# A change to a kernel

A Trainium2 kernel in raw Bass. Each change is traced through the code before it is run; then its result is given, and at the end why.

## The inputs

From the reference program:

~~~python
kernel_name = 'mk_decoder_preln_d4_seqx_r8_e7a077'
~~~

The reference program's inputs, by name, type and shape:

~~~text
x: float32 [8, 256, 128]
ctx_1024: float32 [8, 256, 128]
mask_Bx1xSxS2_ff0: float32 [8, 1, 256, 256]
L0_attn_w_attn: float32 [384, 128]
L0_attn_b_attn: float32 [384]
L0_attn_la_attn: float32 [32, 128]
L0_attn_lb_attn: float32 [384, 32]
L0_attn_w_proj: float32 [128, 128]
L0_attn_b_proj: float32 [128]
L0_attn_la_proj: float32 [32, 128]
L0_attn_lb_proj: float32 [128, 32]
L0_xattn_Wq: float32 [128, 128]
L0_xattn_bq: float32 [128]
L0_xattn_Wk: float32 [128, 128]
L0_xattn_bk: float32 [128]
L0_xattn_Wv: float32 [128, 128]
L0_xattn_bv: float32 [128]
L0_xattn_Wo: float32 [128, 128]
L0_xattn_bo: float32 [128]
L0_ffn_w_gate: int32 [384, 128]
L0_ffn_w_up: int32 [384, 128]
L0_ffn_w_down: int32 [128, 384]
L1_attn_Wq: float32 [128, 128]
L1_attn_Wk: float32 [128, 128]
L1_attn_Wv: float32 [128, 128]
L1_attn_Wo: float32 [128, 128]
L1_xattn_Wgq: float32 [64, 128]
L1_xattn_bgq: float32 [64]
L1_xattn_Wgk: float32 [64, 128]
L1_xattn_bgk: float32 [64]
L1_xattn_w_gate: float32 []
L1_xattn_b_gate: float32 []
L1_xattn_Wh: float32 [128, 128]
L1_xattn_bh: float32 [128]
L1_ffn_gate_w: float32 [8, 128]
L1_ffn_w1: float32 [8, 128, 512]
L1_ffn_w2: float32 [8, 512, 128]
L2_attn_Wq: float32 [128, 128]
L2_attn_Wk: float32 [128, 128]
L2_attn_Wv: float32 [128, 128]
L2_attn_Wo: float32 [128, 128]
L2_xattn_Wq: float32 [128, 128]
L2_xattn_Wk: float32 [128, 128]
L2_xattn_Wv: float32 [128, 128]
L2_ffn_gate_w: float32 [16, 128]
L2_ffn_w1: float32 [16, 128, 256]
L2_ffn_w2: float32 [16, 256, 128]
L3_xattn_wo_w: float32 [128, 128]
L3_xattn_wo_b: float32 [128]
L3_ffn_router_w: float32 [8, 128]
L3_ffn_expert_gate: float32 [8, 128, 256]
L3_ffn_expert_up: float32 [8, 128, 256]
L3_ffn_expert_down: float32 [8, 256, 128]
L3_ffn_shared_gate: float32 [128, 256]
L3_ffn_shared_up: float32 [128, 256]
L3_ffn_shared_down: float32 [256, 128]
~~~

## The kernel

This version passes the check below. Parts that the changes do not touch are left out, as marked.

~~~python
from contextlib import ExitStack
import numpy as np
import concourse.bass as bass
from concourse import mybir
F32 = mybir.dt.float32
BF16 = mybir.dt.bfloat16
I32 = mybir.dt.int32
ALU = mybir.AluOpType
ACT = mybir.ActivationFunctionType
AX = mybir.AxisListType
P = 128
B, S, D = 8, 256, 128
TPB = S // P
NT = B * TPB
H, HD = 16, 8
# ... lines 16 to 19 left out
class Count:
    def __init__(self, sem, n):
        self.sem, self.n = sem, n
    def credit(self, eng):
        eng.sem_inc(self.sem, self.n)
    def now(self, b, k):
        return b * self.n + (self.n + k)
    def before(self, b, k):
        return b * self.n + k
class Chain:
    def __init__(self, eng, count):
        self.eng, self.count, self.k, self.b = eng, count, 0, 0
    def batch(self, b):
        self.b, self.k = b, 0
    def step(self, ins):
        ins.then_inc(self.count.sem, 1)
        self.k += 1
        self.eng.wait_ge(self.count.sem, self.count.now(self.b, self.k))
    def done(self):
        assert self.k == self.count.n, (self.k, self.count.n)
# ... lines 40 to 51 left out
class Mem:
    def __init__(self, nc, ctx):
        def sb(name, shape, dt=F32):
            return ctx.enter_context(nc.sbuf_tensor(name, shape, dt))
# ... lines 56 to 64 left out
        self.ident = sb("ident", [P, P])
# ... lines 66 to 69 left out
    def settle(self, eng):
        eng.sem_inc(self.settled, 1)
# ... lines 72 to 81 left out
def normalize(nc, mem, dve, chain, b, h):
    mean = mem.mv[:, bass.ds(b * TPB, TPB), 0:1].to_broadcast([P, TPB, D])
    rstd = mem.rstd[:, bass.ds(b * TPB, TPB)].unsqueeze(2).to_broadcast([P, TPB, D])
    chain.step(nc.vector.tensor_tensor(h[:], tile2(mem.x, b), mean, ALU.subtract))
    return nc.vector.tensor_tensor(h[:], h[:], rstd, ALU.mult)
def take_stats(nc, mem, dve, chain, b):
    for t in range(TPB):
        chain.step(nc.vector.bn_stats(mem.stats[:, t, :], mem.x[:, bass.ds(b * TPB + t, 1), :]))
        mem.settle(dve)
# ... lines 91 to 96 stand in the diff
          "L2_xattn_Wq", "L2_xattn_Wk", "L2_xattn_Wv"]
BIASES = {"L0_attn_b_attn": 0, "L0_attn_b_proj": 3, "L0_xattn_bq": 4, "L0_xattn_bk": 5, "L0_xattn_bv": 6,
          "L0_xattn_bo": 7, "L1_xattn_bh": 8, "L3_xattn_wo_b": 9}
RANK = 32
LORA_SCALE = 0.5
HID0 = 384
GN = 64
def load_and_turn(nc, mem, w, dram):
    with ExitStack() as ctx:
        sems = ctx.enter_context(Semaphores(nc))
        def sb(name, shape, dt=F32):
            return ctx.enter_context(nc.sbuf_tensor(name, shape, dt))
        def sem(name):
            return sems(name)
# ... lines 111 to 125 left out
        psum = [ctx.enter_context(nc.psum_tensor(f"turn{i}", [P, P], F32)) for i in range(rings)]
# ... lines 127 to 145 left out
        loads = [
# ... lines 147 to 157 left out
            (w["rope"][:], dram["rope"]),
# ... lines 159 to 171 left out
        with nc.Block() as block:
# ... lines 173 to 181 left out
            def _(pool):
                steps = Chain(pool, Count(built, 0))
                for dst in (mem.ident, mem.identb):
# ... lines 185 to 228 left out
            def _(pe):
                pe.wait_ge(built, 4)
                pe.wait_ge(loaded, 16 * len(loads))
                for i, (src, dst) in enumerate(turns):
# ... lines 233 to 238 left out
                    nc.tensor.transpose(psum[i % rings][0:src.shape[1], 0:r], src, mem.ident[0:r, 0:r]).then_inc(turned, 1)
# ... lines 240 to 244 left out
            def _(act):
                for i, (src, dst) in enumerate(turns):
                    if i % 2 == 0:
                        act.wait_ge(turned, i + 1)
                        nc.scalar.copy(dst, psum[i % rings][0:src.shape[1], 0:src.shape[0]]).then_inc(moved_act, 1)
            @block.vector
            def _(dve):
                steps = Chain(dve, Count(chain, 0))
# ... lines 253 to 267 left out
                for dst, src in ((w["L0_attn_w_attn"][:], lora[:, 0:3 * P]), (w["L0_attn_w_proj"][:], lora[:, 3 * P:4 * P])):
                    steps.step(nc.vector.scalar_tensor_tensor(dst, src, LORA_SCALE, dst, ALU.mult, ALU.add))
# ... lines 270 to 298 left out
def multi_head(nc, mem, w, name, *, wq=None, wq_rot=None, wk=None, wk_rot=None, wv=None, wo, bq=None, bk=None, bv=None,
               bo=None, cross=False, lower=True, mask=None, dram_mask=None, scale=1.0, stick=False, relu=False):
# ... lines 301 to 306 left out
    rope = wq_rot is not None
    with ExitStack() as ctx:
        sems = ctx.enter_context(Semaphores(nc))
        def sb(n, shape, dt=F32):
            return ctx.enter_context(nc.sbuf_tensor(f"{name}_{n}", shape, dt))
        def ps(n):
            return ctx.enter_context(nc.psum_tensor(f"{name}_{n}", [P, 512], F32))
        def count(n, k=1):
            return Count(sems(f"{name}_{n}"), k)
        h, hT = sb("h", [P, TPB, D]), sb("hT", [P, S])
        cT = sb("cT", [P, S]) if cross else hT
        qT = sb("qT", [P, S]) if wq is not None else hT
        kTm, kT = sb("kTm", [P, H, S]), sb("kT", [P, S])
        turned = sb("roped", [P, 4, S]) if rope else None
# ... lines 321 to 324 left out
        rec, y, yT = sb("rec", [P, TPB, H, 1]), sb("y", [P, TPB, D]), sb("yT", [P, S])
        proj = sb("proj", [P, TPB, D]) if relu else None
        if dram_mask is not None:
            mrow, mcol = sb("mrow", [P, TPB, S]), sb("mcol", [P, TPB * S])
            msum, junk = sb("msum", [P, RING, 2 * S]), sb("junk", [P, TPB, S])
        if stick:
            z, soft = w["scores"][:, 0:H * WIDTH].rearrange("p (h n) -> p h n", h=H), sb("softplus", [P, H, WIDTH])
        psT, psQ, psK, psO = ps("psT"), ps("psQ"), ps("psK"), ps("psO")
# ... lines 333 to 340 stand in the diff
        s_mturned, s_nm = count("max_turned"), count("neg_max_ready")
        s_logit, s_prob, s_pv = count("logits_done", H), count("probs_ready", H), count("pv_done", H)
        s_y, s_yturned, s_yT, s_out, s_x = (count("y_ready"), count("y_turned"), count("yT_ready"),
                                            count("out_done"), count("x_done"))
        s_mask, s_mt, s_mcol = count("mask_loaded", 16), count("mask_turned"), count("mask_column_ready")
        s_sum = count("masked_logits", H)
        s_z, s_min, s_act, s_ln = count("z_copied", H), count("z_clamped", QUADS), count("exp_done", QUADS), count("ln_done", QUADS)
        s_soft, s_cut = count("softplus_ready", QUADS), count("softplus_masked", QUADS)
        chain = count("dve_chain", 8 + 3 * rope + relu + (wq is not None and not rope))
        layernorm_scales(nc, mem, name, scales)
        with nc.Block() as block:
            if dram_mask is not None:
                @block.sync
                def _(sp):
                    s_mask.credit(sp)
                    with sp.Fori(0, B) as b:
# ... lines 357 to 360 left out
            def _(pool):
                nc.gpsimd.memset(v[:], 1.0).then_inc(ones_set, 1)
                if cross:
                    s_cT.credit(pool)
                    with pool.Fori(0, B) as b:
                        if wk is not None:
                            pool.wait_ge(s_proj.sem, s_proj.before(b, 1))
                        else:
                            pool.wait_ge(s_k.sem, s_k.before(b, H))
                        mem.settle(pool)
                        nc.gpsimd.tensor_copy(cT[:], mem.ctxT[:, bass.ds(b * S, S)]).then_inc(s_cT.sem, 1)
                if stick:
                    s_cut.credit(pool)
                    with pool.Fori(0, B) as b:
                        for c in range(QUADS):
                            pool.wait_ge(s_soft.sem, s_soft.now(b, c + 1))
                            mem.settle(pool)
# ... lines 378 to 383 left out
            def _(pe):
                for c in (s_mt, s_hturned, s_proj, s_score, s_mturned, s_logit, s_pv, s_yturned, s_out):
                    c.credit(pe)
                def project(dst, lhsT, rhs, bias):
                    last = nc.tensor.matmul(dst, lhsT, rhs, start=True, stop=bias is None)
                    if bias is not None:
                        last = nc.tensor.matmul(dst, bias[0], bias[1], start=False, stop=True)
                    return last
                def column_bias(k):
                    return None if k is None else (mem.bias[0:1, k, :], mem.ones_row[0:1, :])
                def row_bias(k):
                    return None if k is None else (mem.ones_row[0:1, 0:P], mem.bias[0:1, k, :])
# ... lines 396 to 406 left out
                def logits(g):
                    for t in range(TPB):
                        n = S - FIRST[t]
                        at = bank[g % RING][:, AT[t]:AT[t] + n]
                        last = nc.tensor.matmul(at, kTm[:, g, t * P:(t + 1) * P], qT[:, FIRST[t]:S],
                                                start=True, stop=stick, skip_group_check=True)
                        if stick:
# ... lines 414 to 436 left out
                                                stop=True, skip_group_check=True)
                    return last
                def weigh(g):
                    for u in range(TPB):
                        tiles = [t for t in range(TPB) if FIRST[t] <= u * P]
                        for j, t in enumerate(tiles):
                            q0 = AT[t] + u * P - FIRST[t]
# ... lines 444 to 473 stand in the diff
                        mem.settle(pe)
                        for t in range(TPB):
                            for u in range(TPB):
                                last = nc.tensor.transpose(psQ[:, t * S + u * P:t * S + (u + 1) * P],
                                                           mrow[:, u, t * P:(t + 1) * P], mem.ident[:])
                        last.then_inc(s_mt.sem, 1)
                    if wq is not None:
                        pe.wait_ge(s_q.sem, s_q.now(b, 1))
                    else:
                        pe.wait_ge(s_hT.sem, s_hT.now(b, 1))
                    if not stick:
                        for g in range(H):
                            pe.wait_ge(s_max.sem, s_max.now(b, g - RING + 1))
                            pe.wait_ge(s_k.sem, s_k.now(b, g + 1))
                            score(g).then_inc(s_score.sem, 1)
                        pe.wait_ge(s_max.sem, s_max.now(b, H))
                        pe.wait_ge(s_hT.sem, s_hT.now(b, 1))
                        mem.settle(pe)
                        for t in range(TPB):
                            last = nc.tensor.transpose(psT[0:H, t * P:(t + 1) * P], mx[:, t, :], mem.ident[:])
                        last.then_inc(s_mturned.sem, 1)
                        pe.wait_ge(s_nm.sem, s_nm.now(b, 1))
                    else:
                        for g in range(H):
                            pe.wait_ge(s_z.sem, s_z.now(b, g - RING + 1))
                            pe.wait_ge(s_k.sem, s_k.now(b, g + 1))
                            logits(g).then_inc(s_logit.sem, 1)
                    pe.wait_ge(s_v.sem, s_v.now(b, 1))
                    pe.wait_ge(s_y.sem, s_y.before(b, 1))
                    for g in range(H + LAG):
                        if g < H and stick:
                            pe.wait_ge(s_cut.sem, s_cut.now(b, g // 4 + 1))
                            pe.wait_ge(s_z.sem, s_z.now(b, min(H, H - RING + g + 1)))
                            pe.wait_ge(s_prob.sem, s_prob.now(b, g - RING + 1))
                            remains(g).then_inc(s_score.sem, 1)
                        elif g < H:
                            pe.wait_ge(s_prob.sem, s_prob.now(b, g - RING + 1))
                            logits(g).then_inc(s_logit.sem, 1)
                        if g >= LAG:
# ... lines 513 to 543 stand in the diff
                        if stick:
                            act.wait_ge(s_score.sem, s_score.before(b, H))
                        nc.scalar.mul(qT[:], psQ[:, 0:S], scale if stick else 1.0).then_inc(s_q.sem, 1)
                    if stick:
                        for c in range(QUADS):
                            d = soft[:, 4 * c:4 * c + 4, :]
                            act.wait_ge(s_min.sem, s_min.now(b, c + 1))
                            nc.scalar.activation(d, d, ACT.Exp).then_inc(s_act.sem, 1)
                            act.wait_ge(s_act.sem, s_act.now(b, c + 1))
                            nc.scalar.activation(d, d, ACT.Ln, bias=1.0).then_inc(s_ln.sem, 1)
                    if dram_mask is not None:
                        act.wait_ge(s_mt.sem, s_mt.now(b, 1))
                        act.wait_ge(s_sum.sem, s_sum.before(b, H))
                        nc.scalar.copy(mcol[:], psQ[:]).then_inc(s_mcol.sem, 1)
                    for g in range(H):
                        done = s_score if stick else s_sum if dram_mask is not None else s_logit
                        src = bank[g % RING] if dram_mask is None else msum[:, g % RING, :]
                        act.wait_ge(done.sem, done.now(b, g + 1))
                        act.wait_ge(s_pv.sem, s_pv.now(b, g - RING + 1))
# ... lines 563 to 571 stand in the diff
                    c.credit(dve)
# ... lines 573 to 582 stand in the diff
                        dve.wait_ge(s_cT.sem, s_cT.now(b, 1))
                    dve.wait_ge(s_logit.sem, s_logit.before(b, H))
                    if stick:
                        dve.wait_ge(s_score.sem, s_score.before(b, H))
                    keys = psK[:, 0:S] if wq is not None else cT[:]
                    if rope:
                        table = w["rope"][:]
                        steps.step(nc.vector.tensor_tensor(turned[:, 0:2, :], psQ[:].rearrange("p (a s) -> p a s", a=2), table, ALU.mult))
                        steps.step(nc.vector.tensor_tensor(turned[:, 2:4, :], psK[:].rearrange("p (a s) -> p a s", a=2), table, ALU.mult))
                        nc.vector.tensor_tensor(qT[:], turned[:, 0, :], turned[:, 1, :], ALU.add).then_inc(s_q.sem, 1)
                        steps.step(nc.vector.tensor_tensor(turned[:, 2, :], turned[:, 2, :], turned[:, 3, :], ALU.add))
                        keys = turned[:, 2, :]
                    dve.wait_ge(s_pv.sem, s_pv.before(b, H))
                    source = (pair[1] if wq is not None else tile2(mem.ctx, b))
                    if wq is not None:
                        source = source.rearrange("p (t h e) -> p t h e", t=TPB, h=H)
                    else:
                        mem.settle(dve)
                        source = source.rearrange("p t (h e) -> p t h e", h=H)
                    nc.vector.tensor_copy(v[:, :, :, 0:HD], source).then_inc(s_v.sem, 1)
                    if wq is not None and not rope:
                        steps.step(nc.vector.tensor_copy(kT[:], keys))
                        keys = kT[:]
                    for g in range(H):
                        nc.vector.tensor_scalar(kTm[:, g, :], keys, w["rows"][:, g:g + 1], None, ALU.mult).then_inc(s_k.sem, 1)
                    if stick:
                        for c in range(QUADS + 1):
                            if c < QUADS:
                                for g in range(4 * c, 4 * c + 4):
                                    dve.wait_ge(s_logit.sem, s_logit.now(b, g + 1))
# ... lines 613 to 620 left out
                    else:
                        dve.wait_ge(s_mturned.sem, s_mturned.before(b, 1))
                        for g in range(H):
                            dve.wait_ge(s_score.sem, s_score.now(b, g + 1))
                            if dram_mask is not None:
# ... lines 626 to 628 left out
                                mem.settle(dve)
                                for t in range(TPB):
                                    last = nc.vector.tensor_tensor_reduce(out=junk[:, t, :], in0=bank[g % RING][:, t * S:(t + 1) * S],
                                                                          in1=mrow[:, t, :], scale=1.0, scalar=LEAST, op0=ALU.add,
# ... lines 633 to 637 left out
                            last.then_inc(s_max.sem, 1)
                        dve.wait_ge(s_mturned.sem, s_mturned.now(b, 1))
                        steps.step(nc.vector.tensor_scalar(nm[0:H, :], psT[0:H, 0:S], -1.0, None, ALU.mult))
                        nc.vector.scalar_tensor_tensor(nm[32:32 + H, :], psT[0:H, 0:S], -1.0, nm[0:H, :], ALU.mult,
                                                       ALU.subtract).then_inc(s_nm.sem, 1)
                    if dram_mask is not None:
                        dve.wait_ge(s_mcol.sem, s_mcol.now(b, 1))
                        for g in range(H):
# ... lines 646 to 651 stand in the diff
                        steps.step(nc.vector.tensor_scalar(rec[:], O[:, :, :, HD:VW], -1.0, 1.0, ALU.mult, ALU.add))
                        dve.wait_ge(s_yturned.sem, s_yturned.before(b, 1))
                        steps.step(nc.vector.tensor_tensor(side, v[:, :, :, 0:HD], rec[:].to_broadcast([P, TPB, H, HD]), ALU.mult))
                        nc.vector.tensor_tensor(side, side, O[:, :, :, 0:HD], ALU.add).then_inc(s_y.sem, 1)
                    else:
                        steps.step(nc.vector.reciprocal(rec[:], O[:, :, :, HD:VW]))
                        dve.wait_ge(s_yturned.sem, s_yturned.before(b, 1))
# ... lines 659 to 665 stand in the diff
                    nc.vector.tensor_tensor(tile2(mem.x, b), tile2(mem.x, b), add, ALU.add).then_inc(s_x.sem, 1)
# ... lines 667 to 673 stand in the diff
    SC = float(D) ** -0.5
    with ExitStack() as ctx:
        sems = ctx.enter_context(Semaphores(nc))
        def sb(n, shape, dt=F32):
            return ctx.enter_context(nc.sbuf_tensor(f"{name}_{n}", shape, dt))
        def ps(n):
            return ctx.enter_context(nc.psum_tensor(f"{name}_{n}", [P, 512], F32))
        def count(n, k=1):
            return Count(sems(f"{name}_{n}"), k)
        h, hT = sb("h", [P, TPB, D]), sb("hT", [P, S])
        cT = None if dilated else sb("cT", [P, S])
        qT, kT = (sb("qT", [P, S]), sb("kT", [P, S])) if causal else (hT, hT if dilated else cT)
        v = h if dilated else sb("v", [P, TPB, D])
        if gnosis:
            gT, sig, mixed = sb("gT", [GN, 2, S]), sb("tanh", [P, TPB, S]), sb("mixed", [P, TPB, S])
            y, yT = sb("y", [P, TPB, D]), sb("yT", [P, S])
        mx, neg, total, rec = sb("mx", [P, TPB, 1]), sb("neg", [P, TPB]), sb("total", [P, TPB]), sb("rec", [P, TPB])
        e, eT = sb("e", [P, TPB, S]), sb("eT", [P, TPB, S])
        psT, psQ, psV, psS, psG, psE, psO, psY = (ps(n) for n in ("psT", "psQ", "psV", "psS", "psG", "psE", "psO", "psY"))
        scales = sems(f"{name}_scales")
        s_h, s_hturned, s_hT, s_cT, s_vc = (count(n) for n in ("h_ready", "h_turned", "hT_ready", "cT_ready", "v_copied"))
        s_proj, s_kv, s_q = count("projected"), count("v_ready"), count("qk_ready")
        s_score, s_tanh, s_neg, s_exp = count("scores_done"), count("tanh_ready"), count("neg_ready"), count("exp_ready")
        s_eturned, s_eT, s_pv = count("e_turned"), count("eT_ready"), count("pv_done")
        s_y, s_yturned, s_yT, s_out, s_x = (count(n) for n in ("y_ready", "y_turned", "yT_ready", "out_done", "x_done"))
        chain = count("dve_chain", 8 + 2 * gnosis + dilated)
        layernorm_scales(nc, mem, name, scales)
        with nc.Block() as block:
            @block.gpsimd
            def _(pool):
                if not dilated:
                    s_cT.credit(pool)
                    with pool.Fori(0, B) as b:
                        pool.wait_ge(s_score.sem, s_score.before(b, 1))
                        pool.wait_ge(s_proj.sem, s_proj.before(b, 1))
                        mem.settle(pool)
                        nc.gpsimd.tensor_copy(cT[:], mem.ctxT[:, bass.ds(b * S, S)]).then_inc(s_cT.sem, 1)
            @block.tensor
            def _(pe):
                for c in (s_hturned, s_proj, s_score, s_eturned, s_pv, s_yturned, s_out):
                    c.credit(pe)
                with pe.Fori(0, B) as b:
                    pe.wait_ge(s_h.sem, s_h.now(b, 1))
                    pe.wait_ge(s_hT.sem, s_hT.before(b, 1))
                    mem.settle(pe)
                    for t in range(TPB):
                        last = nc.tensor.transpose(psT[:, t * P:(t + 1) * P], h[:, t, :], mem.ident[:])
                    last.then_inc(s_hturned.sem, 1)
                    pe.wait_ge(s_hT.sem, s_hT.now(b, 1))
                    if not dilated:
                        pe.wait_ge(s_cT.sem, s_cT.now(b, 1))
                        pe.wait_ge(s_q.sem, s_q.before(b, 1))
                        pe.wait_ge(s_kv.sem, s_kv.before(b, 1))
                        mem.settle(pe)
                    if gnosis:
                        nc.tensor.matmul(psQ[0:GN, 0:S], w["L1_xattn_Wgq"][:], hT[:], start=True, stop=True)
                        nc.tensor.matmul(psQ[0:GN, S:2 * S], w["L1_xattn_Wgk"][:], cT[:], start=True, stop=True
                                         ).then_inc(s_proj.sem, 1)
                    if causal:
                        nc.tensor.matmul(psQ[:, 0:S], w["L2_xattn_Wq"][:], hT[:], start=True, stop=True)
                        nc.tensor.matmul(psQ[:, S:2 * S], w["L2_xattn_Wk"][:], cT[:], start=True, stop=True)
                        for t in range(TPB):
                            last = nc.tensor.matmul(psV[:, t * P:(t + 1) * P], cT[:, t * P:(t + 1) * P],
                                                    w["L2_xattn_Wv"][:], start=True, stop=True)
                        last.then_inc(s_proj.sem, 1)
                    if not dilated:
                        pe.wait_ge(s_q.sem, s_q.now(b, 1))
                    pe.wait_ge(s_exp.sem, s_exp.before(b, 1))
                    pe.wait_ge(s_neg.sem, s_neg.before(b, 1))
                    mem.settle(pe)
# ... lines 744 to 754 left out
                    if gnosis:
                        pe.wait_ge(s_tanh.sem, s_tanh.before(b, 1))
                        mem.settle(pe)
# ... lines 758 to 763 left out
                    mem.settle(pe)
                    for t in range(TPB):
                        for k in range(KEYS[t] // P):
                            last = nc.tensor.transpose(psE[:, k * S + t * P:k * S + (t + 1) * P], e[:, t, k * P:(k + 1) * P],
                                                       mem.ident[:])
# ... lines 769 to 774 left out
                    else:
                        pe.wait_ge(s_x.sem, s_x.before(b, 1))
                    mem.settle(pe)
# ... lines 778 to 782 left out
                    if gnosis:
                        pe.wait_ge(s_y.sem, s_y.now(b, 1))
                        pe.wait_ge(s_x.sem, s_x.before(b, 1))
                        mem.settle(pe)
                        for t in range(TPB):
                            last = nc.tensor.transpose(psY[:, S + t * P:S + (t + 1) * P], y[:, t, :], mem.ident[:])
                        last.then_inc(s_yturned.sem, 1)
                        pe.wait_ge(s_yT.sem, s_yT.now(b, 1))
                        mem.settle(pe)
                        for t in range(TPB):
                            at = psY[:, t * P:(t + 1) * P]
                            nc.tensor.matmul(at, yT[:, t * P:(t + 1) * P], w["L1_xattn_Wh"][:], start=True, stop=False)
# ... lines 795 to 798 left out
            def _(act):
                mine = (s_hT, s_exp, s_eT) + ((s_q, s_tanh, s_yT) if gnosis else ()) + ((s_q,) if causal else ())
# ... lines 801 to 803 left out
                with act.Fori(0, B) as b:
                    act.wait_ge(s_hturned.sem, s_hturned.now(b, 1))
                    act.wait_ge(s_score.sem, s_score.before(b, 1))
                    nc.scalar.copy(hT[:], psT[:, 0:S]).then_inc(s_hT.sem, 1)
                    if gnosis:
                        act.wait_ge(s_proj.sem, s_proj.now(b, 1))
                        nc.scalar.activation(gT[:, 0, :], psQ[0:GN, 0:S], ACT.Tanh, bias=w["bgq"][:])
                        nc.scalar.activation(gT[:, 1, :], psQ[0:GN, S:2 * S], ACT.Tanh, bias=w["bgk"][:]).then_inc(s_q.sem, 1)
# ... lines 812 to 815 left out
                    if causal:
                        act.wait_ge(s_proj.sem, s_proj.now(b, 1))
                        nc.scalar.copy(qT[:], psQ[:, 0:S])
                        nc.scalar.copy(kT[:], psQ[:, S:2 * S]).then_inc(s_q.sem, 1)
                    act.wait_ge(s_neg.sem, s_neg.now(b, 1))
                    act.wait_ge(s_eturned.sem, s_eturned.before(b, 1))
                    act.wait_ge(s_x.sem, s_x.before(b, 1))
# ... lines 823 to 829 left out
                    if causal:
                        nc.scalar.copy(eT[:, 0, :], psE[:, 0:S])
                        nc.scalar.copy(eT[:, 1, P:S], psE[:, S + P:2 * S]).then_inc(s_eT.sem, 1)
                    else:
                        nc.scalar.copy(eT[:], psE[:].rearrange("p (k q) -> p k q", k=TPB)).then_inc(s_eT.sem, 1)
                    if gnosis:
                        act.wait_ge(s_yturned.sem, s_yturned.now(b, 1))
                        act.wait_ge(s_out.sem, s_out.before(b, 1))
                        nc.scalar.copy(yT[:], psY[:, S:2 * S]).then_inc(s_yT.sem, 1)
            @block.vector
            def _(dve):
                for c in (s_h, s_neg, s_x, chain) + (() if dilated else (s_kv,)) + ((s_y,) if gnosis else ()):
                    c.credit(dve)
                steps = Chain(dve, chain)
                dve.wait_ge(scales, 2)
                with dve.Fori(0, B) as b:
                    steps.batch(b)
                    dve.wait_ge(s_hturned.sem, s_hturned.before(b, 1))
                    if dilated:
                        dve.wait_ge(s_pv.sem, s_pv.before(b, 1))
                    normalize(nc, mem, dve, steps, b, h).then_inc(s_h.sem, 1)
                    if not dilated:
                        dve.wait_ge(s_pv.sem, s_pv.before(b, 1))
                    if gnosis:
                        mem.settle(dve)
                        nc.vector.tensor_copy(v[:], tile2(mem.ctx, b)).then_inc(s_kv.sem, 1)
                    if causal:
                        dve.wait_ge(s_proj.sem, s_proj.now(b, 1))
# ... lines 858 to 860 left out
                    if gnosis:
                        dve.wait_ge(s_tanh.sem, s_tanh.now(b, 1))
                        steps.step(nc.vector.tensor_scalar(sig[:], sig[:], 0.5, 1.5, ALU.mult, ALU.add))
# ... lines 864 to 875 left out
                    if gnosis:
# ... lines 877 to 880 left out
                        nc.vector.tensor_tensor(tile2(mem.x, b), tile2(mem.x, b),
                                                psY[:, 0:S].rearrange("p (t d) -> p t d", t=TPB), ALU.add).then_inc(s_x.sem, 1)
                    else:
                        for t in range(TPB):
                            at = mem.x[:, bass.ds(b * TPB + t, 1), :]
                            last = nc.vector.scalar_tensor_tensor(at, psO[:, t * D:(t + 1) * D].unsqueeze(1), rec[:, t:t + 1], at,
                                                                  ALU.mult, ALU.add)
                        last.then_inc(s_x.sem, 1)
                    dve.wait_ge(s_x.sem, s_x.now(b, 1))
                    mem.settle(dve)
                    take_stats(nc, mem, dve, steps, b)
                    steps.done()
def back(k, n):
    return k - 2 if k >= 2 else max(j for j in range(n) if j % 2 == k % 2) - n
def normalize_and_turn(nc, mem, w, name, hT, h_all=None, router=None):
    with ExitStack() as ctx:
        sems = ctx.enter_context(Semaphores(nc))
        def sb(n, shape, dt=F32):
            return ctx.enter_context(nc.sbuf_tensor(f"{name}_{n}", shape, dt))
        def count(n, k=1):
            return Count(sems(f"{name}_{n}"), k)
        h, part = sb("h", [P, TPB, D]), sb("hT_part", [P, S])
        psT = ctx.enter_context(nc.psum_tensor(f"{name}_psT", [P, 512], F32))
        psR = ctx.enter_context(nc.psum_tensor(f"{name}_psR", [P, 512], F32))
        scales = sems(f"{name}_scales")
        s_h, s_turned, s_hT, s_all, s_routed, s_logits = (count(n) for n in (
# ... lines 907 to 909 left out
        with nc.Block() as block:
            @block.vector
            def _(dve):
                for c in (s_h, chain) + ((s_logits,) if router else ()):
                    c.credit(dve)
                steps = Chain(dve, chain)
                dve.wait_ge(scales, 2)
                with dve.Fori(0, B) as b:
                    steps.batch(b)
                    dve.wait_ge(s_turned.sem, s_turned.before(b, 1))
                    normalize(nc, mem, dve, steps, b, h).then_inc(s_h.sem, 1)
                    if h_all is not None:
                        dve.wait_ge(s_h.sem, s_h.now(b, 1))
                        mem.settle(dve)
# ... lines 924 to 930 left out
            def _(pe):
                for c in (s_turned,) + ((s_routed,) if router else ()):
                    c.credit(pe)
                with pe.Fori(0, B) as b:
                    pe.wait_ge(s_h.sem, s_h.now(b, 1))
                    pe.wait_ge(s_hT.sem, s_hT.before(b, 1))
                    mem.settle(pe)
                    for t in range(TPB):
                        last = nc.tensor.transpose(psT[:, t * P:(t + 1) * P], h[:, t, :], mem.ident[:])
                    last.then_inc(s_turned.sem, 1)
                    if router:
                        gate, n, logits = router
                        pe.wait_ge(s_hT.sem, s_hT.now(b, 1))
                        pe.wait_ge(s_logits.sem, s_logits.before(b, 1))
                        mem.settle(pe)
# ... lines 946 to 949 left out
            def _(act):
                for c in (s_hT, s_all):
                    c.credit(act)
                with act.Fori(0, B) as b:
# ... lines 954 to 957 left out
                    nc.scalar.copy(part[:], psT[:, 0:S]).then_inc(s_hT.sem, 1)
                    act.wait_ge(s_hT.sem, s_hT.now(b, 1))
                    mem.settle(act)
                    nc.scalar.copy(hT[:, bass.ds(b * S, S)], part[:]).then_inc(s_all.sem, 1)
def turn_scaled(nc, mem, w, name, h_all, score, hsT):
    with ExitStack() as ctx:
        sems = ctx.enter_context(Semaphores(nc))
        def count(n, k=1):
            return Count(sems(f"{name}_{n}"), k)
        hs = ctx.enter_context(nc.sbuf_tensor(f"{name}_hs", [P, TPB, D], F32))
        psT = ctx.enter_context(nc.psum_tensor(f"{name}_psX", [P, 512], F32))
        s_hs, s_turned, s_kept = count("scaled"), count("scaled_turned"), count("scaled_kept")
        with nc.Block() as block:
            @block.vector
            def _(dve):
                s_hs.credit(dve)
                with dve.Fori(0, B) as b:
# ... lines 975 to 978 left out
            def _(pe):
                s_turned.credit(pe)
                with pe.Fori(0, B) as b:
                    pe.wait_ge(s_hs.sem, s_hs.now(b, 1))
                    pe.wait_ge(s_kept.sem, s_kept.before(b, 1))
                    mem.settle(pe)
                    for t in range(TPB):
                        last = nc.tensor.transpose(psT[:, t * P:(t + 1) * P], hs[:, t, :], mem.ident[:])
                    last.then_inc(s_turned.sem, 1)
            @block.scalar
            def _(act):
                s_kept.credit(act)
                with act.Fori(0, B) as b:
                    act.wait_ge(s_turned.sem, s_turned.now(b, 1))
                    mem.settle(act)
                    nc.scalar.copy(hsT[:, bass.ds(b * S, S)], psT[:, 0:S]).then_inc(s_kept.sem, 1)
def experts(nc, mem, w, name, members, func, gates=None, stats=True):
# ... lines 996 to 1001 left out
    with ExitStack() as ctx:
        sems = ctx.enter_context(Semaphores(nc))
        def sb(n, shape, dt=F32):
            return ctx.enter_context(nc.sbuf_tensor(f"{name}_{n}", shape, dt))
        def ps(n):
            return [ctx.enter_context(nc.psum_tensor(f"{name}_{n}{i}", [P, 512], F32)) for i in range(2)]
        def count(n, k=1):
            return Count(sems(f"{name}_{n}"), k)
# ... lines 1010 to 1019 left out
        with nc.Block() as block:
            @block.tensor
            def _(pe):
# ... lines 1023 to 1025 left out
                def down(b, j):
                    pe.wait_ge(s_hid.sem, s_hid.now(b, (j + 1) * G))
                    pe.wait_ge(s_add.sem, s_add.now(b, back(j, J) + 1))
                    mem.settle(pe)
# ... lines 1030 to 1034 left out
                with pe.Fori(0, B) as b:
                    for u, (j, g) in enumerate(units):
                        source, w1, wup, _, _ = members[j]
                        pe.wait_ge(s_hid.sem, s_hid.now(b, back(u, U) + 1))
                        mem.settle(pe)
# ... lines 1040 to 1050 left out
            def _(act):
                s_act.credit(act)
                act.preload_act_table(func)
                with act.Fori(0, B) as b:
# ... lines 1055 to 1066 left out
            def _(dve):
                for c in (s_add,) + ((chain,) if chain.n else ()) + ((s_hid,) if glu else ()):
                    c.credit(dve)
                steps = Chain(dve, chain)
                def add(b, j):
                    dve.wait_ge(s_down.sem, s_down.now(b, j + 1))
                    dve.wait_ge(s_add.sem, s_add.now(b, j))
                    if members[j][4] is None:
                        last = nc.vector.tensor_tensor(tile2(mem.x, b), tile2(mem.x, b),
                                                       psY[j % 2][:, 0:S].rearrange("p (t d) -> p t d", t=TPB), ALU.add)
                    else:
                        for t in range(TPB):
                            at = mem.x[:, bass.ds(b * TPB + t, 1), :]
                            last = nc.vector.scalar_tensor_tensor(at, psY[j % 2][:, t * D:(t + 1) * D].unsqueeze(1),
                                                                  gate[:, t, members[j][4]:members[j][4] + 1], at, ALU.mult, ALU.add)
                    last.then_inc(s_add.sem, 1)
                with dve.Fori(0, B) as b:
                    steps.batch(b)
                    if gates is not None:
                        dve.wait_ge(s_add.sem, s_add.before(b, J))
                        mem.settle(dve)
                        steps.step(nc.vector.tensor_copy(gate[:], tile2(gates, b)))
                    for u, (j, g) in enumerate(units):
# ... lines 1090 to 1096 left out
                        if g is groups[-1] and j > 0:
                            add(b, j - 1)
                    add(b, J - 1)
                    if stats:
                        dve.wait_ge(s_add.sem, s_add.now(b, J))
                        mem.settle(dve)
                        take_stats(nc, mem, dve, steps, b)
                    steps.done()
def route_expert_choice(nc, mem, w, name, logits, gates, E, keep):
    with ExitStack() as ctx:
        sems = ctx.enter_context(Semaphores(nc))
        def sb(n, shape, dt=F32):
            return ctx.enter_context(nc.sbuf_tensor(f"{name}_{n}", shape, dt))
        def sem(n):
            return sems(f"{name}_{n}")
        R = B * E
        mx, total = sb("mx", [P, NT, 1]), sb("total", [P, NT, 1])
        ex, ready = sb("exp", [P, NT, E]), sb("probs", [P, TPB, B, E])
# ... lines 1115 to 1120 left out
        with nc.Block() as block:
            @block.vector
            def _(dve):
                steps = Chain(dve, Count(chain, 0))
# ... lines 1125 to 1128 left out
                steps.step(nc.vector.tensor_reduce(total[:], ex[:], AX.X, ALU.add))
                steps.step(nc.vector.reciprocal(total[:], total[:]))
                steps.step(nc.vector.tensor_tensor(ready[:].rearrange("p t b e -> p b t e"), ex[:].rearrange("p (b t) e -> p b t e", t=TPB),
                                                   total[:].rearrange("p (b t) a -> p b t a", t=TPB).to_broadcast([P, B, TPB, E]), ALU.mult))
# ... lines 1133 to 1143 left out
                steps.step(nc.vector.tensor_copy(gates[:].rearrange("p (b t) e -> p t b e", t=TPB),
                                                 psC[:, 0:TPB * R].rearrange("p (t b e) -> p t b e", t=TPB, b=B)))
# ... lines 1146 to 1150 left out
            def _(pe):
                pe.wait_ge(chain, 5)
                for t in range(TPB):
                    last = nc.tensor.transpose(psR[0:R, t * P:(t + 1) * P], ready[:, t, :, :].rearrange("p b e -> p (b e)"), mem.ident[:])
                last.then_inc(turned, 1)
                pe.wait_ge(chain, 7 + 2 * (keep // 8))
                for t in range(TPB):
                    last = nc.tensor.transpose(psC[:, t * R:(t + 1) * R], chosen[:, t * P:(t + 1) * P], mem.ident[0:R, 0:R])
# ... lines 1159 to 1167 left out
def route_top2(nc, mem, w, name, logits, gates, E, capacity):
    with ExitStack() as ctx:
        sems = ctx.enter_context(Semaphores(nc))
        def sb(n, shape, dt=F32):
            return ctx.enter_context(nc.sbuf_tensor(f"{name}_{n}", shape, dt))
        def sem(n):
            return sems(f"{name}_{n}")
# ... lines 1175 to 1179 left out
        ahead = sb("ahead", [P, NT, E])
        psR = ctx.enter_context(nc.psum_tensor(f"{name}_psR", [P, 2, NT, E], F32))
        chain, e_done, ranked = sem("chain"), sem("exp_done"), sem("ranked")
        with nc.Block() as block:
# ... lines 1184 to 1189 left out
                nc.tensor.matmul(psR[:, 0, :, :], w["earlier"][:], count[:], start=True, stop=True)
                nc.tensor.matmul(psR[:, 1, :, :], w["ones"][:], count[:], start=True, stop=True).then_inc(ranked, 1)
            @block.vector
            def _(dve):
                steps = Chain(dve, Count(chain, 0))
                dve.wait_ge(e_done, 1)
                steps.step(nc.vector.tensor_scalar(probs[:], probs[:], 1.0, None, ALU.add))
                steps.step(nc.vector.reciprocal(probs[:], probs[:]))
                first_best(nc, steps, w, probs[:], val[0][:], equal[:], key[:], one[0][:], E)
                steps.step(nc.vector.scalar_tensor_tensor(rest[:], one[0][:], -2.0, probs[:], ALU.mult, ALU.add))
                first_best(nc, steps, w, rest[:], val[1][:], equal[:], key[:], one[1][:], E)
                steps.step(nc.vector.tensor_tensor(count[:], one[0][:], one[1][:], ALU.add))
                assert steps.k == 14
                steps.step(nc.vector.tensor_tensor(total[:], val[0][:], val[1][:], ALU.add))
                steps.step(nc.vector.tensor_scalar(total[:], total[:], 1e-6, None, ALU.add))
# ... lines 1205 to 1208 left out
                steps.step(nc.vector.tensor_tensor(one[0][:], one[0][:], one[1][:], ALU.add))
# ... lines 1210 to 1215 left out
def route_top1(nc, mem, w, name, logits, gates, score, E):
    with ExitStack() as ctx:
        sems = ctx.enter_context(Semaphores(nc))
        def sb(n, shape, dt=F32):
            return ctx.enter_context(nc.sbuf_tensor(f"{name}_{n}", shape, dt))
        def sem(n):
            return sems(f"{name}_{n}")
# ... lines 1223 to 1236 left out
def decoder(nc, dram, out):
    with ExitStack() as ctx:
        def sb(name, shape, dt=F32):
            return ctx.enter_context(nc.sbuf_tensor(name, shape, dt))
        mem = Mem(nc, ctx)
# ... lines 1242 to 1249 left out
        w["rope"] = sb("rope_cos_sin", [P, 2, S])
# ... lines 1251 to 1272 left out
        multi_head(nc, mem, w, "L0a", wq=W0[:, 0:P], wk=W0[:, P:2 * P], wv=W0[:, 2 * P:3 * P], wo=w["L0_attn_w_proj"][:],
                   bq=0, bk=1, bv=2, bo=3, mask=causal, scale=qk)
        multi_head(nc, mem, w, "L0x", wq=w["L0_xattn_Wq"][:], wk=w["L0_xattn_Wk"][:], wv=w["L0_xattn_Wv"][:],
                   wo=w["L0_xattn_Wo"][:], bq=4, bk=5, bv=6, bo=7, cross=True, mask=trinity, scale=qk)
        with nc.sbuf_tensor("hT0", [P, NT * P], F32) as hT:
            normalize_and_turn(nc, mem, w, "L0n", hT)
            experts(nc, mem, w, "L0f", [(hT, w["L0_ffn_w_gate"][:], w["L0_ffn_w_up"][:], w["L0_ffn_w_down"][:], None)], ACT.Silu)
        multi_head(nc, mem, w, "L1a", wq=w["L1_attn_Wq"][:], wk=w["L1_attn_Wk"][:], wv=w["L1_attn_Wv"][:],
                   wo=w["L1_attn_Wo"][:], scale=qk, stick=True)
        single_head(nc, mem, w, "L1x", "gnosis")
        with nc.sbuf_tensor("hT1", [P, NT * P], F32) as hT, nc.sbuf_tensor("logits1", [P, NT, 8], F32) as logits, \
                nc.sbuf_tensor("gates1", [P, NT, 8], F32) as gates:
# ... lines 1285 to 1289 left out
        multi_head(nc, mem, w, "L2a", wq=w["L2_attn_Wq"][:], wq_rot=w["L2_attn_Wq_rot"][:], wk=w["L2_attn_Wk"][:],
                   wk_rot=w["L2_attn_Wk_rot"][:], wv=w["L2_attn_Wv"][:], wo=w["L2_attn_Wo"][:], mask=causal, scale=qk)
        single_head(nc, mem, w, "L2x", "causal")
        with nc.sbuf_tensor("hT2", [P, NT * P], F32) as hT, nc.sbuf_tensor("logits2", [P, NT, 16], F32) as logits, \
                nc.sbuf_tensor("gates2", [P, NT, 16], F32) as gates:
# ... lines 1295 to 1301 left out
        with nc.sbuf_tensor("hT3", [P, NT * P], F32) as hT, nc.sbuf_tensor("hsT3", [P, NT * P], F32) as hsT, \
                nc.sbuf_tensor("h3", [P, NT, D], F32) as h_all, nc.sbuf_tensor("logits3", [P, NT, 8], F32) as logits, \
                nc.sbuf_tensor("gates3", [P, NT, 8], F32) as gates, nc.sbuf_tensor("score3", [P, NT], F32) as score:
# ... lines 1305 to 1347 left out
~~~

## The check

Each version is built for the chip and then run in the instruction-level simulator with its race detector on. The run must end, and the outputs must be finite and agree with the reference within bounds. A version can fail by a data race, a semaphore race, a deadlock, NaN or inf, wrong values, a read of memory that it has not written, or a refusal by the build. The simulator fills memory that was never written with NaN and refuses most reads of bytes that still belong to an earlier tile.

## Change 1, to the kernel above

~~~diff
--- before.py
+++ after.py
@@ -91,6 +91,10 @@
         chain.step(nc.vector.bn_aggr(mem.agg[:, t, :], mem.stats[:, t, :]))
         mem.settle(dve)
     chain.step(nc.vector.tensor_copy(mem.mv[:, bass.ds(b * TPB, TPB), :], mem.agg[:]))
+def each_batch(eng, batch):
+    with eng.Fori(0, B - 1) as b:
+        batch(b, False)
+    batch(B - 1, True)
 SQUARE = ["L1_attn_Wq", "L1_attn_Wk", "L1_attn_Wv", "L1_attn_Wo", "L1_xattn_Wh",
           "L2_attn_Wq", "L2_attn_Wk", "L2_attn_Wv", "L2_attn_Wo", "L3_xattn_wo_w", "L0_attn_w_proj"]
 DIRECT = ["L0_xattn_Wq", "L0_xattn_Wk", "L0_xattn_Wv", "L0_xattn_Wo",
@@ -333,8 +337,12 @@
         bank = [ps(f"bank{i}") for i in range(RING)]
         O = psO[:, 0:TPB * H * VW].rearrange("p (t h e) -> p t h e", t=TPB, h=H)
         pair = psT[:, 0:S], psT[:, S:2 * S]
+        ahead = wq is not None and not rope
+        turned_y = psQ[:, S:2 * S] if ahead else pair[1]
+        result = psK[:, S:2 * S] if ahead else psK[:, 0:S]
         scales = sems(f"{name}_scales")
         ones_set = sems(f"{name}_v_ones")
+        first_chain = sems(f"{name}_first_chain")
         s_h, s_hturned, s_hT, s_cT = count("h_ready"), count("h_turned"), count("hT_ready"), count("cT_ready")
         s_proj, s_q, s_k, s_v = count("projected"), count("q_ready"), count("k_ready", H), count("v_ready")
         s_score, s_max = count("scores_done", H), count("max_done", H)
@@ -444,30 +452,30 @@
                             last = nc.tensor.matmul(O[:, u, g, :], probs[:, g % RING, q0:q0 + P], v[:, t, g, :],
                                                     start=j == 0, stop=j == len(tiles) - 1)
                     return last
-                with pe.Fori(0, B) as b:
+                def turn(b):
                     pe.wait_ge(s_h.sem, s_h.now(b, 1))
-                    if not stick:
-                        pe.wait_ge(s_nm.sem, s_nm.before(b, 1))
                     mem.settle(pe)
                     for t in range(TPB):
                         last = nc.tensor.transpose(psT[:, t * P:(t + 1) * P], h[:, t, :], mem.ident[:])
                     last.then_inc(s_hturned.sem, 1)
-                    if wq is not None:
-                        if cross:
-                            pe.wait_ge(s_cT.sem, s_cT.now(b, 1))
-                        pe.wait_ge(s_hT.sem, s_hT.now(b, 1))
-                        pe.wait_ge(s_q.sem, s_q.before(b, 1))
-                        pe.wait_ge(s_x.sem, s_x.before(b, 1))
-                        pe.wait_ge(s_yT.sem, s_yT.before(b, 1))
-                        mem.settle(pe)
-                        project(psQ[:, 0:S], wq, hT[:], column_bias(bq))
-                        project(psK[:, 0:S], wk, cT[:], column_bias(bk))
-                        if rope:
-                            project(psQ[:, S:2 * S], wq_rot, hT[:], None)
-                            project(psK[:, S:2 * S], wk_rot, hT[:], None)
-                        for t in range(TPB):
-                            last = project(psT[:, S + t * P:S + (t + 1) * P], cT[:, t * P:(t + 1) * P], wv, row_bias(bv))
-                        last.then_inc(s_proj.sem, 1)
+                def projections(b, kept):
+                    if cross:
+                        pe.wait_ge(s_cT.sem, s_cT.now(b, 1))
+                    pe.wait_ge(s_hT.sem, s_hT.now(b, 1))
+                    for sem, value in kept:
+                        pe.wait_ge(sem, value)
+                    mem.settle(pe)
+                    project(psQ[:, 0:S], wq, hT[:], column_bias(bq))
+                    project(psK[:, 0:S], wk, cT[:], column_bias(bk))
+                    if rope:
+                        project(psQ[:, S:2 * S], wq_rot, hT[:], None)
+                        project(psK[:, S:2 * S], wk_rot, hT[:], None)
+                    for t in range(TPB):
+                        last = project(psT[:, S + t * P:S + (t + 1) * P], cT[:, t * P:(t + 1) * P], wv, row_bias(bv))
+                    last.then_inc(s_proj.sem, 1)
+                def batch(b, final):
+                    if rope:
+                        projections(b, ((s_q.sem, s_q.before(b, 1)), (s_x.sem, s_x.before(b, 1)), (s_yT.sem, s_yT.before(b, 1))))
                     if dram_mask is not None:
                         pe.wait_ge(s_mask.sem, s_mask.now(b, 16))
                         pe.wait_ge(s_mcol.sem, s_mcol.before(b, 1))
@@ -513,31 +521,35 @@
                             pe.wait_ge(s_prob.sem, s_prob.now(b, g - LAG + 1))
                             mem.settle(pe)
                             weigh(g - LAG).then_inc(s_pv.sem, 1)
+                    if not final:
+                        turn(b + 1)
+                        if ahead:
+                            projections(b + 1, ((s_k.sem, s_k.now(b, H)), (s_v.sem, s_v.now(b, 1))))
                     pe.wait_ge(s_y.sem, s_y.now(b, 1))
                     mem.settle(pe)
                     for t in range(TPB):
-                        last = nc.tensor.transpose(psT[:, S + t * P:S + (t + 1) * P], y[:, t, :], mem.ident[:])
+                        last = nc.tensor.transpose(turned_y[:, t * P:(t + 1) * P], y[:, t, :], mem.ident[:])
                     last.then_inc(s_yturned.sem, 1)
                     pe.wait_ge(s_yT.sem, s_yT.now(b, 1))
-                    if wq is None:
+                    if not rope:
                         pe.wait_ge(s_x.sem, s_x.before(b, 1))
-                        mem.settle(pe)
                     mem.settle(pe)
                     for t in range(TPB):
-                        last = project(psK[:, t * P:(t + 1) * P], yT[:, t * P:(t + 1) * P], wo, row_bias(bo))
+                        last = project(result[:, t * P:(t + 1) * P], yT[:, t * P:(t + 1) * P], wo, row_bias(bo))
                     last.then_inc(s_out.sem, 1)
+                turn(0)
+                if ahead:
+                    projections(0, ())
+                each_batch(pe, batch)
             @block.scalar
             def _(act):
                 for c in (s_hT, s_yT, s_mcol) + (s_prob,) + ((s_act, s_ln) if stick else ()) + ((s_q,) if wq is not None and not rope else ()):
                     c.credit(act)
                 act.preload_act_table_set("natural_log_exp_and_others")
-                with act.Fori(0, B) as b:
+                def keep_h(b):
                     act.wait_ge(s_hturned.sem, s_hturned.now(b, 1))
-                    if wq is not None:
-                        act.wait_ge(s_proj.sem, s_proj.before(b, 1))
-                    else:
-                        act.wait_ge(s_logit.sem, s_logit.before(b, H))
                     nc.scalar.copy(hT[:], pair[0]).then_inc(s_hT.sem, 1)
+                def batch(b, final):
                     if wq is not None and not rope:
                         act.wait_ge(s_proj.sem, s_proj.now(b, 1))
                         act.wait_ge(s_logit.sem, s_logit.before(b, H))
@@ -563,9 +575,17 @@
                         nc.scalar.activation(probs[:, g % RING, 0:WIDTH], src[:, 0:WIDTH], ACT.Exp,
                                              scale=1.0 if stick else scale
                                              ).then_inc(s_prob.sem, 1)
+                    if not final:
+                        if wq is not None:
+                            act.wait_ge(s_proj.sem, s_proj.now(b, 1))
+                        else:
+                            act.wait_ge(s_logit.sem, s_logit.now(b, H))
+                        keep_h(b + 1)
                     act.wait_ge(s_yturned.sem, s_yturned.now(b, 1))
                     act.wait_ge(s_out.sem, s_out.before(b, 1))
-                    nc.scalar.copy(yT[:], pair[1]).then_inc(s_yT.sem, 1)
+                    nc.scalar.copy(yT[:], turned_y).then_inc(s_yT.sem, 1)
+                keep_h(0)
+                each_batch(act, batch)
             @block.vector
             def _(dve):
                 for c in (s_h, s_k, s_v, s_y, s_x, s_sum, chain) + ((s_z, s_min, s_soft) if stick else (s_max, s_nm)) + ((s_q,) if rope else ()):
@@ -573,10 +593,8 @@
                 steps = Chain(dve, chain)
                 dve.wait_ge(scales, 2)
                 dve.wait_ge(ones_set, 1)
-                with dve.Fori(0, B) as b:
+                def batch(b, final):
                     steps.batch(b)
-                    dve.wait_ge(s_hturned.sem, s_hturned.before(b, 1))
-                    normalize(nc, mem, dve, steps, b, h).then_inc(s_h.sem, 1)
                     if wq is not None:
                         dve.wait_ge(s_proj.sem, s_proj.now(b, 1))
                     else:
@@ -646,6 +664,9 @@
                             dve.wait_ge(s_logit.sem, s_logit.now(b, g + 1))
                             dve.wait_ge(s_prob.sem, s_prob.now(b, g - RING + 1))
                             nc.vector.tensor_tensor(msum[:, g % RING, :], bank[g % RING][:], mcol[:], ALU.add).then_inc(s_sum.sem, 1)
+                    if not final:
+                        dve.wait_ge(s_hturned.sem, s_hturned.now(b, 1))
+                        normalize(nc, mem, dve, steps, b + 1, h).then_inc(s_h.sem, 1)
                     dve.wait_ge(s_pv.sem, s_pv.now(b, H))
                     side = y[:].rearrange("p t (h e) -> p t h e", h=H)
                     if stick:
@@ -659,7 +680,7 @@
                         nc.vector.tensor_tensor(side, O[:, :, :, 0:HD], rec[:].to_broadcast([P, TPB, H, HD]),
                                                 ALU.mult).then_inc(s_y.sem, 1)
                     dve.wait_ge(s_out.sem, s_out.now(b, 1))
-                    add = psK[:, 0:S].rearrange("p (t d) -> p t d", t=TPB)
+                    add = result.rearrange("p (t d) -> p t d", t=TPB)
                     if relu:
                         steps.step(nc.vector.tensor_scalar(proj[:], add, 0.0, None, ALU.max))
                         add = proj[:]
@@ -667,7 +688,10 @@
                     dve.wait_ge(s_x.sem, s_x.now(b, 1))
                     mem.settle(dve)
                     take_stats(nc, mem, dve, steps, b)
-                    steps.done()
+                    if not final:
+                        steps.done()
+                normalize(nc, mem, dve, Chain(dve, Count(first_chain, 0)), 0, h).then_inc(s_h.sem, 1)
+                each_batch(dve, batch)
 def single_head(nc, mem, w, name, kind):
     gnosis, causal, dilated = kind == "gnosis", kind == "causal", kind == "dilated"
     KEYS = (P, S) if causal else (S, S)
~~~

### Trace

1. The hunks in order.
   - `each_batch`: a `Fori` over `B - 1` = 7 trips, then a static trip 7 with `final=True`.
   - Buffers: `ahead`, `turned_y` (psQ upper half if `ahead`, else `pair[1]` = psT columns 256:512), `result` (psK upper or lower half), and semaphore `first_chain`.
   - PE head: the loop becomes `turn`, `projections` and `batch`. The waits on `s_nm.before` and `s_hturned.before` go.
   - PE tail: `turn(b + 1)`, and `projections(b + 1)` if `ahead`, come before the y transpose. The `s_x.before` wait becomes `if not rope`.
   - ACT: the hT copy becomes `keep_h`, run for b + 1 after the exponentials. yT is copied from `turned_y`.
   - DVE: `normalize` for b + 1 moves before the `s_pv` wait. The add reads `result`. `steps.done()` is skipped on the last trip.

2. Do the loop and counters still agree? `credit` gives n and `now(b, k)` is `b * n + n + k`, so with n = 1, `now(0,1)` = 2, `now(3,1)` = 5, `now(7,1)` = 9. `turn(0)` and `keep_h(0)` run ahead of the loop. Trips 0..6 produce 1..7, and trip 7 produces nothing further, so `s_h`, `s_hturned`, `s_hT` and `s_proj` each get 8 increments besides the credit. `before(b + 1, 1)` = b + 2 = `now(b, 1)`, which keeps the pool's cT wait consistent.

3. Does the DVE chain break? The first `normalize` uses `Count(first_chain, 0)`: one step, waiting for 1. In batch b the step for b + 1 replaces the step formerly made for b, so n steps per trip remain. Trip 7 makes n - 1 steps and has no successor, and `if not final: steps.done()` avoids the assert. This closes.

4. Is h overwritten too early? DVE waits `s_hturned.now(b, 1)` before normalizing b + 1, so turn(b) has read h. PE waits `s_h.now(b + 1, 1)`. `mem.x`, `mv` and `rstd` are read at batch b + 1, while `take_stats` of batch b touches only slice b of `mv`. The first reads are of layer inputs, guarded by `scales`.

5. Does the order deadlock? PE at the tail of trip 3 waits for h(4). DVE sends it before `s_pv.now(3, H)` and needs only hturned(3). ACT needs proj(3), or the logits of 3, and then hturned(4). PE's projections(4) wait for hT(4), `s_k.now(3, H)` and `s_v.now(3, 1)`, all earlier on DVE. Then DVE sends y(3) once pv(3) is complete. No cycle shows in the printed waits.

6. The `ahead` case (L0a, L0x, L1a). psT: turn(4) writes the lower half after hT(3) was copied; for softmax heads nm(3) was read before `s_nm.now(3,1)`. projections(4) write the upper half after hT(4) and v(3), so no reader of that bank is outstanding. psQ lower half: q(3) was waited through `s_q.now(3,1)`. The y(3) transpose goes to the psQ upper half. ACT reads q(4) only after yT(3) on its own in-order queue, and PE waits for yT(3).

7. psK in that case: keys(4) sit in the lower half while the output of batch 3 goes to the upper. DVE adds output 3 after `s_out.now(3,1)` and reads keys(4) afterwards. The next write of the upper half waits `s_x.before`. Could `start=True` of the output destroy keys(4)? The Trainium skill's PSUM page says that `first_mm` clears bits, not data, and the key group is already closed. The data survive.

8. SBUF in that case: is hT still read when `keep_h(4)` overwrites it? ACT waits `s_proj.now(3, 1)`, and projections are its only readers there. Where `wq` is None, qT is hT, and ACT waits `s_logit.now(3, H)`, behind all scores and logits. Both close.

9. The remaining case: `ahead` false. That holds for L2a, whose call passes `wq_rot`, so `rope` is true; it also covers any head with `wq` None. Here `turned_y = pair[1]` and `pair[0]` share the tensor psT, `[P, 512]` F32 = 2048 bytes, exactly one bank, all partitions.
   PE issues in trip 0:
   - `turn(b + 1)`: transposes into psT columns 0:256, then `s_hturned` reaches 3.
   - No `projections(1)`, since `if ahead:` is false, so the `s_hT.now(1, 1)` wait inside it is not met here.
   - `pe.wait_ge(s_y.sem, s_y.now(b, 1))`, value 2.
   - Transposes of y(0) into psT columns 256:512.

10. What does ACT do meanwhile? `keep_h(1)` waits `s_hturned.now(1, 1)` = 3, then runs `nc.scalar.copy(hT[:], pair[0])`, a read of psT columns 0:256 that increments `s_hT` to 3. Does `s_y` = 2 imply that this copy ended? DVE produces y(0) after `s_pv.now(0, H)`, a reciprocal, and `s_yturned.before(0, 1)`. None follows from `s_hT` = 3. pv(0) depends on the exponentials, which precede `keep_h(1)` on ACT, so it does not cover the copy either. PE's next wait for `s_hT.now(1,1)` is in trip 1, after the y transposes.

11. The bytes differ, columns 0:256 against 256:512. Does that close it? The Trainium skill's PSUM page says that PE writing and ScalarE reading one bank and quadrant at once is a collision, disjoint columns included, and that PSUM must be guarded by bank and quadrant, not address. So it stays open.

12. Can they overlap in time? After the last weigh PE spends two transposes on turn(1) and ACT then copies 256 columns. DVE in parallel needs only a 32-element reciprocal and a 256-element multiply. Both finish in the same region of time, so overlap is plausible in each trip 0..6. In the old order the wait for `s_hT.now(b,1)` in the projections, or before the scores, stood between the h copy and the y transpose of the same trip; moving the turn for b + 1 ahead of the y transpose removed that cover.

13. Remaining places in L2a: projections(1) wait q, x and yT of batch 0 as before, so psQ, psK and the psT upper half are safe by data. yT(0) is read after `keep_h(1)` on ACT, and PE waits `s_yT.now(0,1)` before the output matmul into psK. Whether `Semaphores` has room for one more name is in lines left out; growth is one per head.

14. Weighing: counters, data dependences and liveness close. The one fault is the unordered pair on the psT bank, ACT's read in `keep_h(b + 1)` against PE's y(b) transpose in the heads that are not `ahead`. The lack of order is certain in the code; actual overlap depends on timing, and a detector that looks at bytes alone would let it through. The forecast is a PSUM bank conflict, first in L2a.

Verdict before the run: it fails with a data race (chance of passing: 32 in 100).

### Result

The version failed with a data race.

~~~text
PsumBankConflict: PSUM bank conflict (core 0): PE WRITE(L2a_psT) and the earlier Activation READ(L2a_psT) both use PSUM bank 0, partitions 0-31, and nothing orders them: the earlier instruction is Activation instruction #817 and engine PE is only synchronized with Activation instructions through #816.
Prior Instruction I-6638 : ACT TensorCopy wait:S[L2a_h_turned]>=R[Activation_tmp_6635] out=[dt.float32@L2a_hT_set:[[256, 128], [1, 256]]] in=[dt.float32@L2a_psT_set:[[512, 128], [1, 256]]]  update:S[L2a_hT_ready]++1
Current Instruction I-6204 :  PE Matmult out=[dt.float32@L2a_psT_set+256:[[512, 128], [1, 128]]] in=[dt.float32@ident_set:[[128, 128], [1, 128]], dt.float32@L2a_y_set:[[256, 128], [1, 128]]] start_tensor_calc=True stop_tensor_calc=True is_transpose=True tile_size=(128, 128) tile_position=(0, 0) 
~~~

## Trying a fix

Steps 9 to 12 found it: PE's y transpose into `L2a_psT`, columns 256:384, is ordered after Activation #816, not #817, the read of columns 0:256 in `keep_h(b + 1)`. A non-`ahead` head needs PE to wait for `s_hT.now(b + 1, 1)`, as `projections` does elsewhere.

~~~diff
--- before.py
+++ after.py
@@ -526,4 +526,6 @@
                         if ahead:
                             projections(b + 1, ((s_k.sem, s_k.now(b, H)), (s_v.sem, s_v.now(b, 1))))
+                        else:
+                            pe.wait_ge(s_hT.sem, s_hT.now(b + 1, 1))
                     pe.wait_ge(s_y.sem, s_y.now(b, 1))
                     mem.settle(pe)
~~~

The wait puts the copy of hT(b + 1) before the y transposes in `rope` heads and in heads without `wq`. ACT reaches that copy needing only finished projections or logits and `turn(b + 1)`, so no cycle arises, and no count changes. The last trip has no next copy and no wait. The risk left is a later head, likely one without `wq`, whose left-out mask lines may hide a second fault. Chance of passing: 87 in 100.

The patched version passed the check.

The run confirms that the added wait clears the check; the patched version was not run on a chip. It cures the fault and gives up the overlap of the hT copy with the y transposes in non-`ahead` heads. No run tested heads without `wq` alone. The forecast's "needing only finished projections or logits and `turn(b + 1)`" is false: ACT's queue also puts the exponentials first, complete before PE's last `weigh`.

## Why change 1 failed

The deciding rule is on the Trainium skill's PSUM page: order engines by bank and quadrant, disjoint columns included. In the kernel before the change, PE met `pe.wait_ge(s_hT.sem, s_hT.now(b, 1))` before the y transposes of the same trip.

A chip would be at risk as well (not run): by that page an overlap raises `PSUM_COLLISION` and colliding reads mostly return wrong data.

The trace in hindsight. The forecast was right, by the real cause. Steps 9 to 11 decided it. The result settles step 14's doubt about "a detector that looks at bytes alone": this checker works by bank.

Step 2 is false in "trip 7 produces nothing further": with `rope`, `batch` calls `projections(b, ...)` itself, so trip 7 makes the eighth `s_proj` increment; with `wq` None there are none. Step 1 lists the dropped `s_hturned.before` wait under the PE head, but the diff removes it from DVE, ahead of `normalize`. Step 5 is false in "all earlier on DVE": hT(4) is ACT's copy in `keep_h(4)`, and only the `s_k` and `s_v` increments come from DVE. Its "needs only hturned(3)" is false as well: DVE's queue puts the earlier waits of trip 3 first, in softmax heads `s_mturned.now(b, 1)` among them, and PE makes that increment before its tail. The conclusion that there is no cycle stands.

Step 12's "Both finish in the same region of time" was a guess; the message reports missing order, not measured overlap. Step 13 left the room in `Semaphores` open because its lines are left out; the patched version, which keeps the added name, was built and passed.

To carry over. When work for the next batch is moved ahead of a PSUM write, check that on every branch, including those that skip the block holding the old wait, the write is still ordered, directly or through a chain of waits, against the other engines' accesses to the same bank and quadrants, whichever columns they touch.
